# A change to a kernel

A Trainium2 kernel in Tile for eight cores. Each change is traced through the code before it is run; then its result is given, and at the end why.

## The inputs

From the reference program:

~~~python
kernel_name = 'mk_flamingo_gated_d1_seqx_r4_38a899'
~~~

The reference program's inputs, by name, type and shape, before any split over the cores:

~~~text
x: bfloat16 [8, 256, 256]
ctx_512: bfloat16 [8, 256, 128]
g_xattn: bfloat16 [1]
g_ffn: bfloat16 [1]
L0_xattn_Wq: bfloat16 [256, 256]
L0_xattn_bq: bfloat16 [256]
L0_xattn_Wk: bfloat16 [128, 256]
L0_xattn_bk: bfloat16 [256]
L0_xattn_Wv: bfloat16 [128, 256]
L0_xattn_bv: bfloat16 [256]
L0_xattn_Wo: bfloat16 [256, 256]
L0_xattn_bo: bfloat16 [256]
L0_ffn_w1: bfloat16 [8, 256, 704]
L0_ffn_w3: bfloat16 [8, 256, 704]
L0_ffn_w2: bfloat16 [8, 704, 256]
~~~

## The kernel

This version passes the check below.

~~~python
from concourse import mybir
BF = mybir.dt.bfloat16
F32 = mybir.dt.float32
ALU = mybir.AluOpType
ACT = mybir.ActivationFunctionType
GROUPS = [list(range(8))]
EIGHT = ("core_a", "core_b", "hbm")
def input_shard_spec():
    return {
        "x": (EIGHT, None, None),
        "ctx_512": (EIGHT, None, None),
        "L0_ffn_w1": (EIGHT, None, None),
        "L0_ffn_w3": (EIGHT, None, None),
        "L0_ffn_w2": (EIGHT, None, None),
    }
def kernel(tc, ins, outs):
    nc = tc.nc
    with (
        tc.sbuf_pool(name="const", bufs=1) as cp,
        tc.sbuf_pool(name="work", bufs=2) as wp,
        tc.sbuf_pool(name="pt", bufs=4) as ptp,
        tc.psum_pool(name="ps_s", bufs=2) as pss,
        tc.psum_pool(name="ps_m", bufs=4) as psm,
    ):
        x2r = cp.tile([128, 2, 256], BF, name="x2r")
        xcr = cp.tile([128, 2, 256], BF, name="xcr")
        every = cp.tile([64, 16, 2, 256], BF, name="every")
        with tc.manual_schedule():
            body(tc, nc, ins, outs[0], cp, wp, ptp, pss, psm, x2r, xcr, every)
def body(tc, nc, ins, out, cp, wp, ptp, pss, psm, x2r, xcr, every):
    ones = cp.tile([128, 256], BF, name="ones")
    nc.vector.memset(ones[:], 1.0)
    brow = cp.tile([128, 2, 16, 32], BF, name="brow")
    nc.vector.memset(brow[:], 0.0)
    bv_row = cp.tile([128, 256], BF, name="bv_row")
    nc.vector.memset(bv_row[:], 0.0)
    wk_pad = cp.tile([128, 16, 32], BF, name="wk_pad")
    nc.vector.memset(wk_pad[:, :, 16:32], 0.0)
    wo = cp.tile([128, 3, 256], BF, name="wo")
    nc.vector.memset(wo[:, 2, :], 0.0)
    zeros = cp.tile([128, 272], BF, name="zeros")
    nc.vector.memset(zeros[:], 0.0)
    v_aug = cp.tile([128, 2, 16, 17], BF, name="v_aug")
    nc.vector.memset(v_aug[:, :, :, 16:17], 1.0)
    x_sb = cp.tile([128, 2, 256], BF, name="x_sb")
    nc.sync.dma_start(out=x_sb[:], in_=ins["x"][0, :, :].rearrange("(p t) d -> p t d", t=2))
    ctx_sb = cp.tile([128, 2, 128], BF, name="ctx_sb")
    nc.gpsimd.dma_start(out=ctx_sb[:], in_=ins["ctx_512"][0, :, :].rearrange("(p k) c -> p k c", k=2))
    wq_sb = cp.tile([128, 2, 256], BF, name="wq_sb")
    nc.sync.dma_start(out=wq_sb[:], in_=ins["L0_xattn_Wq"][:, :].rearrange("(k p) c -> p k c", p=128))
    wk_sb = cp.tile([128, 256], BF, name="wk_sb")
    nc.scalar.dma_start(out=wk_sb[:], in_=ins["L0_xattn_Wk"][:, :])
    nc.scalar.preload_act_table(ACT.Exp)
    for i, b in ((1, "L0_xattn_bk"), (0, "L0_xattn_bq")):
        nc.sync.dma_start(out=brow[0:1, i, :, 0:16], in_=ins[b][:].unsqueeze(0).rearrange("o (h i) -> o h i", i=16))
    wv_sb = cp.tile([128, 256], BF, name="wv_sb")
    nc.sync.dma_start(out=wv_sb[:], in_=ins["L0_xattn_Wv"][:, :])
    nc.sync.dma_start(out=wo[:, 0:2, :], in_=ins["L0_xattn_Wo"][:, :].rearrange("(k p) o -> p k o", p=128))
    w1_sb = cp.tile([128, 2, 704], BF, name="w1_sb")
    w3_sb = cp.tile([128, 2, 704], BF, name="w3_sb")
    w2_sb = cp.tile([128, 6, 256], BF, name="w2_sb")
    nc.sync.dma_start(out=w1_sb[:], in_=ins["L0_ffn_w1"][0, :, :].rearrange("(k p) f -> p k f", p=128))
    nc.sync.dma_start(out=w3_sb[:], in_=ins["L0_ffn_w3"][0, :, :].rearrange("(k p) f -> p k f", p=128))
    nc.sync.dma_start(out=w2_sb[:, 0:5, :], in_=ins["L0_ffn_w2"][0, 0:640, :].rearrange("(k p) f -> p k f", p=128))
    nc.sync.dma_start(out=w2_sb[0:64, 5, :], in_=ins["L0_ffn_w2"][0, 640:704, :])
    ident = cp.tile([128, 128], BF, name="ident")
    nc.gpsimd.affine_select(
        out=ident[:], in_=ones[:, 0:128], compare_op=ALU.is_equal, fill=0.0, base=0,
        pattern=[[-1, 128]], channel_multiplier=1,
    )
    wq_pad = cp.tile([128, 2, 16, 32], BF, name="wq_pad")
    nc.gpsimd.memset(wq_pad[:, :, :, 16:32], 0.0)
    mhalf = cp.tile([128, 1], F32, name="mhalf")
    nc.gpsimd.memset(mhalf[:], -0.5)
    g_sb = cp.tile([128, 2], BF, name="g_sb")
    nc.gpsimd.dma_start(out=bv_row[0:1, :], in_=ins["L0_xattn_bv"][:].unsqueeze(0))
    nc.gpsimd.dma_start(out=g_sb[:, 0:1], in_=ins["g_xattn"][:].unsqueeze(0).partition_broadcast(128))
    nc.gpsimd.dma_start(out=wo[0:1, 2, :], in_=ins["L0_xattn_bo"][:].unsqueeze(0))
    tg = cp.tile([128, 2], F32, name="tg")
    warm = psm.tile([128, 256], F32, name="warm", tag="m")
    def warm_up(n):
        for _ in range(n):
            nc.tensor.matmul(warm[:], lhsT=ones[:, 0:128], rhs=ones[:], start=True, stop=True)
    warm_up(11)
    def transposed(src, dst, evac):
        n = src.shape[1] // 128
        ps = psm.tile([128, n, 128], BF, name="ps_t", tag="m")
        for k in range(n):
            nc.tensor.transpose(ps[:, k, :], src[:, k * 128:(k + 1) * 128], ident[:])
        evac(out=dst, in_=ps[:])
    def rstd(var, name, eps=1e-5):
        rs = wp.tile([128, 1], F32, name=name)
        nc.gpsimd.tensor_scalar(out=rs[:], in0=var, scalar1=eps, scalar2=None, op0=ALU.add)
        nc.gpsimd.tensor_tensor(out=rs[:], in0=rs[:], in1=mhalf[:], op=ALU.pow)
        return rs
    ctxT = cp.tile([128, 2, 128], BF, name="ctxT")
    kT = cp.tile([128, 4, 256], BF, name="kT")
    qTs = [cp.tile([128, 4, 128], BF, name=f"qT{t}") for t in range(2)]
    mvs = [cp.tile([128, 2], F32, name=f"mv{t}") for t in range(2)]
    xnTs = [cp.tile([128, 2, 128], BF, name=f"xnT{t}") for t in range(2)]
    wk_l = wk_pad[:].rearrange("p h i -> p (h i)")
    wq_l = wq_pad[:].rearrange("p k h i -> p k (h i)")
    b_l = brow[:].rearrange("p b h i -> p b (h i)")
    rss = [None, None]
    def stats(t):
        st = wp.tile([128, 6], F32, name="st")
        nc.vector.bn_stats(out=st[:], in_=x_sb[:, t, :])
        nc.vector.bn_aggr(out=mvs[t][:], in_=st[:])
        rss[t] = rstd(mvs[t][:, 1:2], "rs")
    def normed(t):
        xn = wp.tile([128, 256], BF, name="xn")
        nc.vector.tensor_scalar(out=xn[:], in0=x_sb[:, t, :], scalar1=mvs[t][:, 0:1], scalar2=rss[t][:], op0=ALU.subtract, op1=ALU.mult)
        return xn
    def keys(c2, evac):
        ps = psm.tile([128, 2, 256], F32, name="ps_k", tag="m")
        for cc in range(2):
            c = c2 * 2 + cc
            nc.tensor.matmul(ps[:, cc, :], lhsT=wk_l[:, c * 128:(c + 1) * 128], rhs=ctxT[:], start=True, stop=False)
            nc.tensor.matmul(ps[:, cc, :], lhsT=b_l[:, 1, c * 128:(c + 1) * 128], rhs=ones[:], start=False, stop=True)
        evac(out=kT[:, c2 * 2:c2 * 2 + 2, :], in_=ps[:])
    def queries(t, c2, evac):
        ps = psm.tile([128, 2, 128], F32, name="ps_q", tag="m")
        for cc in range(2):
            c = c2 * 2 + cc
            nc.tensor.matmul(ps[:, cc, :], lhsT=b_l[:, 0, c * 128:(c + 1) * 128], rhs=ones[:, 0:128], start=True, stop=False)
            for k in range(2):
                nc.tensor.matmul(ps[:, cc, :], lhsT=wq_l[:, k, c * 128:(c + 1) * 128], rhs=xnTs[t][:, k, :], start=False, stop=(k == 1))
        evac(out=qTs[t][:, c2 * 2:c2 * 2 + 2, :], in_=ps[:])
    V, A = nc.vector.tensor_copy, nc.scalar.copy
    stats(0)
    nc.vector.tensor_copy(out=wk_pad[:, :, 0:16], in_=wk_sb[:].rearrange("p (h i) -> p h i", i=16))
    transposed(ctx_sb[:].rearrange("p k c -> p (k c)"), ctxT[:], A)
    warm_up(2)
    keys(0, A)
    nc.vector.tensor_copy(out=wq_pad[:, :, :, 0:16], in_=wq_sb[:].rearrange("p k (h i) -> p k h i", i=16))
    xn0 = normed(0)
    transposed(xn0[:], xnTs[0][:], V)
    stats(1)
    keys(1, V)
    queries(0, 0, A)
    xn1 = normed(1)
    def fill(t, n):
        for _ in range(n):
            nc.tensor.matmul(o_pss[t][:], lhsT=zeros[:, 0:128], rhs=zeros[:], start=False, stop=False)
    def values():
        ps = psm.tile([128, 2, 256], F32, name="ps_v", tag="m")
        for k in range(2):
            nc.tensor.matmul(ps[:, k, :], lhsT=ctxT[:, k, :], rhs=wv_sb[:], start=True, stop=False)
            nc.tensor.matmul(ps[:, k, :], lhsT=ones[:, 0:128], rhs=bv_row[:], start=False, stop=True)
        nc.vector.tensor_copy(out=v_aug[:, :, :, 0:16], in_=ps[:].rearrange("p k (h i) -> p k h i", i=16))
    pts = {}
    o_pss = {}
    def scores(n):
        t, c2, jp = n // 4, n // 2 % 2, n % 2
        s_ps = pss.tile([128, 2, 2, 2, 128], F32, name="s_ps", tag="s")
        for cc in range(2):
            for kc in range(2):
                for jj in range(2):
                    j, c = jp * 2 + jj, c2 * 2 + cc
                    nc.tensor.matmul(
                        s_ps[:, jj, cc, kc, :],
                        lhsT=kT[32 * j:32 * j + 16, c, kc * 128:(kc + 1) * 128],
                        rhs=qTs[t][32 * j:32 * j + 16, c, :], start=True, stop=True,
                    )
        pt = ptp.tile([128, 2, 2, 2, 128], BF, name="pt")
        nc.scalar.activation(out=pt[:], in_=s_ps[:], func=ACT.Exp, scale=0.25)
        pts[n] = pt
    def weighted(n, extra=0):
        t, c2, jp = n // 4, n // 2 % 2, n % 2
        if n % 4 == 0:
            o_ps = psm.tile([128, 16, 17], F32, name="o_ps", tag="m")
            nc.tensor.matmul(o_ps[:], lhsT=zeros[:, 0:128], rhs=zeros[:], start=True, stop=False)
            o_pss[t] = o_ps
        o_ps = o_pss[t]
        fill(t, extra)
        for jj in range(2):
            for cc in range(2):
                h = (c2 * 2 + cc) * 4 + jp * 2 + jj
                for kc in range(2):
                    nc.tensor.matmul(
                        o_ps[:, h, :], lhsT=pts[n][:, jj, cc, kc, :], rhs=v_aug[:, kc, h, :],
                        start=False, stop=(n % 4 == 3 and jj == 1 and cc == 1 and kc == 1),
                    )
    def normalise(t):
        o_ps = o_pss[t]
        rl = wp.tile([128, 16], F32, name="rl")
        nc.vector.reciprocal(out=rl[:], in_=o_ps[:, :, 16])
        on = wp.tile([128, 16, 16], BF, name="on")
        nc.vector.tensor_tensor(out=on[:], in0=o_ps[:, :, 0:16], in1=rl[:].unsqueeze(2).to_broadcast([128, 16, 16]), op=ALU.mult)
        oT = wp.tile([128, 2, 128], BF, name="oT")
        transposed(on[:].rearrange("p h i -> p (h i)"), oT[:], nc.vector.tensor_copy)
        return oT
    def project_bias():
        y_ps = psm.tile([128, 256], F32, name="y_ps", tag="m")
        nc.tensor.matmul(y_ps[:], lhsT=ones[:, 0:128], rhs=wo[:, 2, :], start=True, stop=False)
        return y_ps
    def project(t, oT, y_ps):
        for c in range(2):
            nc.tensor.matmul(y_ps[:], lhsT=oT[:, c, :], rhs=wo[:, c, :], start=False, stop=(c == 1))
        x2 = wp.tile([128, 256], BF, name="x2")
        total = wp.tile([128, 1], F32, name="total")
        nc.vector.scalar_tensor_tensor(
            out=x2[:], in0=y_ps[:], scalar=tg[:, 0:1], in1=x_sb[:, t, :], op0=ALU.mult, op1=ALU.add, accum_out=total[:],
        )
        xc = wp.tile([128, 256], BF, name="xc")
        nc.vector.tensor_scalar(out=xc[:], in0=x2[:], scalar1=256.0, scalar2=total[:], op0=ALU.mult, op1=ALU.subtract)
        a = cc_.remote_dma_broadcast_einops(xcr[:, t, :], xc[:], remote_sem=cc_.sems[3 * t], rearrange="R (S i) d -> S (R i) d")
        b = cc_.remote_dma_broadcast_einops(x2r[:, t, :], x2[:], remote_sem=cc_.sems[3 * t + 1], rearrange="R (S i) d -> S (R i) d")
        return a, b
    hs = [cp.tile([128, 768], BF, name=f"h{t}") for t in range(2)]
    F0 = (0, 384)
    FN = (384, 320)
    def ffn_in(t, evac):
        sq = wp.tile([128, 256], BF, name="sq")
        var = wp.tile([128, 1], F32, name="var")
        nc.scalar.activation(out=sq[:], in_=xcr[:, t, :], func=ACT.Square, scale=1.0 / 16.0, accum_out=var[:])
        rs = rstd(var[:], "rsf", 65536e-5)
        xT = wp.tile([128, 2, 128], BF, name="xTf")
        transposed(xcr[:, t, :], xT[:], evac)
        return rs, xT
    def gate(rs):
        scal = wp.tile([128, 1], F32, name="scal")
        nc.gpsimd.tensor_tensor(out=scal[:], in0=rs[:], in1=tg[:, 1:2], op=ALU.mult)
        return scal
    def ffn_up(t, xT):
        ps = [[None, None], [None, None]]
        for q in range(2):
            f0, n = F0[q], FN[q]
            for i, w in enumerate((w1_sb, w3_sb)):
                if q == 0:
                    p = pss.tile([128, 1024], F32, name="gu_ps", tag="s")
                else:
                    p = psm.tile([128, 512], F32, name="gu_ps", tag="m")
                ps[q][i] = p
                for k in range(2):
                    nc.tensor.matmul(p[:, 0:n], lhsT=xT[:, k, :], rhs=w[:, k, f0:f0 + n], start=(k == 0), stop=(k == 1))
        return ps
    def ffn_mid(t, rs, ps):
        h = hs[t]
        for q in range(2):
            f0, n = F0[q], FN[q]
            g_ps, u_ps = ps[q]
            sg = wp.tile([128, 384], BF, name="sg")
            nc.scalar.activation(out=sg[:, 0:n], in_=g_ps[:, 0:n], func=ACT.Silu, scale=rs[:])
            nc.vector.tensor_tensor(out=h[:, f0:f0 + n], in0=sg[:, 0:n], in1=u_ps[:, 0:n], op=ALU.mult)
    def ffn_turn(t):
        hT = wp.tile([128, 6, 128], BF, name="hT")
        for q in range(2):
            transposed(hs[t][:, q * 384:(q + 1) * 384], hT[:, q * 3:q * 3 + 3, :], A if q == 0 else V)
        return hT
    def ffn_out(t, hT, scal):
        f_ps = psm.tile([128, 256], F32, name="f_ps", tag="m")
        for f in range(6):
            nc.tensor.matmul(f_ps[:], lhsT=hT[:, f, :], rhs=w2_sb[:, f, :], start=(f == 0), stop=(f == 5))
        res = wp.tile([128, 256], BF, name="res")
        nc.vector.scalar_tensor_tensor(out=res[:], in0=f_ps[:], scalar=scal[:], in1=x2r[:, t, :], op0=ALU.mult, op1=ALU.add)
        inc = cc_.remote_dma_broadcast_einops(every[:, :, t, :], res[:], remote_sem=cc_.sems[3 * t + 2], repeat="R (b i) d -> S (b R) i d", sizes={"b": 8})
        return inc
    def store(t):
        nc.sync.dma_start(
            out=out[:, :, :].flatten().rearrange("(p i t d) -> t p i d", p=64, i=16, t=2)[t],
            in_=every[:, :, t, :],
        )
    with tc.collective(replica_groups=GROUPS, shared_outs=[xcr[:], x2r[:], every[:]], sems=6) as cc_:
        scores(0)
        scores(1)
        queries(0, 1, V)
        values()
        scores(2)
        transposed(xn1[:], xnTs[1][:], V)
        weighted(0)
        scores(3)
        nc.gpsimd.dma_start(out=g_sb[:, 1:2], in_=ins["g_ffn"][:].unsqueeze(0).partition_broadcast(128))
        nc.scalar.activation(out=tg[:, 0:1], in_=g_sb[:, 0:1], func=ACT.Tanh)
        queries(1, 0, V)
        queries(1, 1, V)
        weighted(1)
        scores(4)
        weighted(2)
        nc.scalar.activation(out=tg[:, 1:2], in_=g_sb[:, 1:2], func=ACT.Tanh)
        scores(5)
        weighted(3)
        nc.gpsimd.memset(w2_sb[64:128, 5, :], 0.0)
        for t in range(2):
            nc.gpsimd.memset(hs[t][:, 704:768], 0.0)
        y_ps = project_bias()
        weighted(4, 2)
        scores(6)
        oT = normalise(0)
        weighted(5, 2)
        scores(7)
        ia, ib = project(0, oT, y_ps)
        weighted(6, 3)
        y_ps = project_bias()
        fill(1, 2)
        weighted(7)
        nc.scalar.preload_act_table(ACT.Silu)
        cc_.wait_inc(cc_.sems[0], ia, acquire=[xcr[:, 0, :]])
        oT = normalise(1)
        rsA, xTA = ffn_in(0, A)
        ja, jb = project(1, oT, y_ps)
        gA = ffn_up(0, xTA)
        scalA = gate(rsA)
        cc_.wait_inc(cc_.sems[1], ib, acquire=[x2r[:, 0, :]])
        ffn_mid(0, rsA, gA)
        cc_.wait_inc(cc_.sems[3], ja, acquire=[xcr[:, 1, :]])
        rsB, xTB = ffn_in(1, V)
        hTA = ffn_turn(0)
        gB = ffn_up(1, xTB)
        inc0 = ffn_out(0, hTA, scalA)
        scalB = gate(rsB)
        ffn_mid(1, rsB, gB)
        hTB = ffn_turn(1)
        cc_.wait_inc(cc_.sems[2], inc0, acquire=[every[:, :, 0, :]])
        cc_.wait_inc(cc_.sems[4], jb, acquire=[x2r[:, 1, :]])
        inc1 = ffn_out(1, hTB, scalB)
        store(0)
        cc_.wait_inc(cc_.sems[5], inc1, acquire=[every[:, :, 1, :]])
    store(1)
~~~

## The check

Each version is built for the chip and then run in the instruction-level simulator with its race detector on. The run must end, and the outputs must be finite and agree with the reference within bounds. A version can fail by a data race, a semaphore race, a deadlock, NaN or inf, wrong values, a read of memory that it has not written, or a refusal by the build. The simulator fills memory that was never written with NaN and refuses most reads of bytes that still belong to an earlier tile. Tile gives a tile its slot at its first write; tiles of one tag take their slots in the order in which the code first writes them, while other ready work may be reordered; a deadlock over slots is found when the kernel is built.

## Change 1, to the kernel above

~~~diff
--- before.py
+++ after.py
@@ -1,10 +1,12 @@
 from concourse import mybir
+from concourse.libnrt import ArmIdentity, get_dma_mask_from_physical
 BF = mybir.dt.bfloat16
 F32 = mybir.dt.float32
 ALU = mybir.AluOpType
 ACT = mybir.ActivationFunctionType
 GROUPS = [list(range(8))]
 EIGHT = ("core_a", "core_b", "hbm")
+PLACE = {a.logical: a.pa for a in (ArmIdentity(k, n=128) for k in range(128))}
 def input_shard_spec():
     return {
         "x": (EIGHT, None, None),
@@ -24,10 +26,10 @@
     ):
         x2r = cp.tile([128, 2, 256], BF, name="x2r")
         xcr = cp.tile([128, 2, 256], BF, name="xcr")
-        every = cp.tile([64, 16, 2, 256], BF, name="every")
+        stages = [nc.dram_tensor(f"stage{t}", [8, 8, 16, 256], BF) for t in range(2)]
         with tc.manual_schedule():
-            body(tc, nc, ins, outs[0], cp, wp, ptp, pss, psm, x2r, xcr, every)
-def body(tc, nc, ins, out, cp, wp, ptp, pss, psm, x2r, xcr, every):
+            body(tc, nc, ins, outs[0], cp, wp, ptp, pss, psm, x2r, xcr, stages)
+def body(tc, nc, ins, out, cp, wp, ptp, pss, psm, x2r, xcr, stages):
     ones = cp.tile([128, 256], BF, name="ones")
     nc.vector.memset(ones[:], 1.0)
     brow = cp.tile([128, 2, 16, 32], BF, name="brow")
@@ -254,14 +256,27 @@
             nc.tensor.matmul(f_ps[:], lhsT=hT[:, f, :], rhs=w2_sb[:, f, :], start=(f == 0), stop=(f == 5))
         res = wp.tile([128, 256], BF, name="res")
         nc.vector.scalar_tensor_tensor(out=res[:], in0=f_ps[:], scalar=scal[:], in1=x2r[:, t, :], op0=ALU.mult, op1=ALU.add)
-        inc = cc_.remote_dma_broadcast_einops(every[:, :, t, :], res[:], remote_sem=cc_.sems[3 * t + 2], repeat="R (b i) d -> S (b R) i d", sizes={"b": 8})
-        return inc
+        send_home(t, res[:], stages[t], cc_.sems[3 * t + 2])
+    def send_home(t, src, stage, sem):
+        for arm in tc.SwitchCoreId([mybir.EngineType.Pool, mybir.EngineType.SP], n=128):
+            me = arm.logical % 8
+            pa = PLACE[arm.logical - me]
+            mask = get_dma_mask_from_physical(arm.pa.phys, pa.phys)
+            cc_.remote_dma(
+                stage[:, me, :, :], src,
+                remote_sem=sem, pid=pa.pnc, routing_id=arm.pa.rid, dma_engine_mask=mask,
+            )
+            if me == 0:
+                cc_.wait_inc(sem, sum(
+                    get_dma_mask_from_physical(PLACE[arm.logical + r].phys, pa.phys).bit_count() for r in range(8)
+                ), acquire=[stage[:]])
+                store(t)
     def store(t):
         nc.sync.dma_start(
             out=out[:, :, :].flatten().rearrange("(p i t d) -> t p i d", p=64, i=16, t=2)[t],
-            in_=every[:, :, t, :],
+            in_=stages[t][:].rearrange("b e i d -> (b e) i d"),
         )
-    with tc.collective(replica_groups=GROUPS, shared_outs=[xcr[:], x2r[:], every[:]], sems=6) as cc_:
+    with tc.collective(replica_groups=GROUPS, shared_outs=[xcr[:], x2r[:], *(st[:] for st in stages)], sems=6) as cc_:
         scores(0)
         scores(1)
         queries(0, 1, V)
@@ -307,13 +322,9 @@
         rsB, xTB = ffn_in(1, V)
         hTA = ffn_turn(0)
         gB = ffn_up(1, xTB)
-        inc0 = ffn_out(0, hTA, scalA)
         scalB = gate(rsB)
         ffn_mid(1, rsB, gB)
+        ffn_out(0, hTA, scalA)
         hTB = ffn_turn(1)
-        cc_.wait_inc(cc_.sems[2], inc0, acquire=[every[:, :, 0, :]])
         cc_.wait_inc(cc_.sems[4], jb, acquire=[x2r[:, 1, :]])
-        inc1 = ffn_out(1, hTB, scalB)
-        store(0)
-        cc_.wait_inc(cc_.sems[5], inc1, acquire=[every[:, :, 1, :]])
-    store(1)
+        ffn_out(1, hTB, scalB)
~~~

### Trace

1. The diff, in order:
 - Import of `ArmIdentity` and `get_dma_mask_from_physical`; module table `PLACE` over 128 logical cores.
 - `every` ([64,16,2,256] bf16, 16 KiB per partition in SBUF) goes; two DRAM tensors `stage0` and `stage1`, [8,8,16,256] bf16, arrive.
 - `ffn_out` no longer broadcasts; it calls `send_home`, which uses sems 2 and 5.
 - `send_home` opens 128 arms on Pool and SP. Each arm sends to its group's core 0; the `me == 0` arm waits and stores.
 - `store` reads `stages[t]`; `shared_outs` lists both stages.
 - At the tail, `ffn_out(0, ...)` moves after `ffn_mid(1, ...)`; the old waits on sems 2 and 5 and both outer `store` calls go.

2. Space. SBUF loses 16 KiB per partition and gains nothing. The stages are 8·8·16·256·2 = 524288 bytes each, in HBM. PSUM pools are unaltered: `s` is two slots of two banks, `m` four of one bank.

3. Does the layout still match? On core S after the exchange `"R (S i) d -> S (R i) d"`, partition p of `res` is (batch b, i) with p = 16b + i, for sequence slice S. The old route put it at row b·8 + S.
 Now core S writes `stage[:, me, :, :]`, so (b, i, d) lands at stage[b, S, i, d]. `"b e i d -> (b e) i d"` gives row b·8 + S again.
 Core 0, p = 0: b = 0, row 0. Core 3, p = 37: b = 2, i = 5, row 19. Core 7, p = 127: b = 7, i = 15, row 63. In `out`, row 19 begins at 19·8192 = 2·65536 + 3·8192, which is batch 2, slice 3. The values match the old ones.

4. Shapes of the DMAs. The store is [64,16,256] on both sides. The send is [8,16,256] from [128,256]: 32768 elements on both sides, in the same order (b, i, d). The SBUF side steps partitions in dim 0 only, and the (b, i) split lies on the DRAM side, where the Trainium skill's DMA page wants blocking to be done. Whether `remote_dma` demands equal ranks is not printed; the element streams agree, so nothing printed makes this wrong.

5. Is every stage byte written before the store reads it? Eight senders write e = 0..7, each covering all b, i and d: 8·32768 = 262144 elements, the whole tensor. Core 0 sends to itself too, since the send precedes `if me == 0`. The slices are disjoint, so no two writes overlap.

6. Does the wait count every sender? Sender r uses the mask `get_dma_mask_from_physical(arm.pa.phys, pa.phys)`. The waiter sums `get_dma_mask_from_physical(PLACE[arm.logical + r].phys, pa.phys).bit_count()` for r = 0..7. With `arm.logical` = 0, `PLACE[0 + r]` is the place of arm r, so source, destination and mask are the same in each term.
 If each mask bit posts one increment, the total is met only when all eight transfers have landed, with none left over. The Trainium skill's DMA page says each participating engine's increment is a strongly ordered write behind its data, so a full sum means landed data. How `remote_dma` turns a mask into increments is not printed, but the sum is built on that rule.

7. Can other increments meet the wait? Sem 3t+2 is 2 for t = 0 and 5 for t = 1. Sems 0 and 3 carry `xc`, 1 and 4 carry `x2`. Each home semaphore has one wait per core and eight senders. On cores 1 to 7 sems 2 and 5 receive nothing, and no wait names them there. A semaphore race does not arise.

8. Removed waits. Sem 2 and 5 waits on `every` guarded only the two stores. Both reappear in the `me == 0` arm, with `acquire=[stage[:]]` ahead of `store(t)`. The sem 4 wait still precedes `ffn_out(1, ...)`, which reads `x2r[:, 1, :]`; the sem 1 wait still precedes `ffn_out(0, ...)`.

9. Can core 0 block something its peers need? In its arm for t = 0, SP or Pool waits for eight sends of tile 0. A peer's send needs `xcr[:, 0]` and `x2r[:, 0]` from core 0, and by program order also tile 1's `xc` on sem 3, since `ffn_in(1)` and `ffn_mid(1)` come first. Core 0's `ja, jb = project(1, ...)` stands well before its `ffn_out(0)`, so those sends are issued before the wait. Its own Pool work for tile 1, `rstd` and `gate(rsB)`, also precedes it. For t = 1 a peer needs nothing that core 0 sends after its first wait. No cycle.

10. Slots of tag `m` after the move. Code order of first writes: ps_t of `ffn_in(1)` (call it slot 0), two of `ffn_turn(0)` (1, 2), two `gu_ps` (3, 0), `f_ps` for t = 0 (1), two ps_t of `ffn_turn(1)` (2, 3), last `f_ps` (0). `ffn_mid` makes no `m` tile, so this order equals the old one. Each reuse waits for a reader already earlier in code: slot 3 for `ffn_mid(1)`, slot 0 for the same. The `s` pair for `ffn_up(1)` waits for `ffn_mid(0)`. No slot deadlock.

11. Work tiles. `res`, `hT` and `scal` are made twice with `bufs=2`; none is overwritten while a send reads it. DVE order alters only in that tile 0's `res` follows `ffn_mid(1)`; it reads `scalA`, `x2r[:, 0, :]` and `f_ps`, all ready.

12. Who writes `out` now? Only cores with `me == 0`. On cores 1 to 7 `out` stays unwritten, where the earlier code stored everywhere. If every core's copy were compared, NaN fill would fail the run. No output placement is printed; the check speaks only of "the outputs". This stays the largest doubt, and no line closes it.

13. Weighing. Layout, counts, waits, slots and blocking order close on the printed lines. The riskiest access is core 0's read of `stages[t]` after remote writes, closed by the `wait_inc` over eight mask counts with `acquire=[stage[:]]`. Left open are the output copies on cores 1 to 7 and then the builder's view of the 3-D to 2-D send. The forecast is a pass, with NaN from unwritten copies as the first alternative and a refusal next.

Verdict before the run: it passes the check (chance of passing: 66 in 100).

### Result

The version passed the check.

## Why change 1 passed

A near version deadlocked:

~~~text
concourse.bass_interp.DeadlockException: Deadlock detected!
 Core 0 deadlocked waiting for Sem103 (collective_2_88), sem=96 is_ge 128 in instruction I-2443
 Core 0 deadlocked waiting for Sem97 (barrier_Pool_Activation_PE_DVE_SP_release), sem=0 is_ge 1 in instruction I-2376
~~~

From that version to this one:

~~~diff
--- before.py
+++ after.py
@@ -268,5 +268,7 @@
             )
             if me == 0:
-                cc_.wait_inc(sem, 128, acquire=[stage[:]])
+                cc_.wait_inc(sem, sum(
+                    get_dma_mask_from_physical(PLACE[arm.logical + r].phys, pa.phys).bit_count() for r in range(8)
+                ), acquire=[stage[:]])
                 store(t)
     def store(t):
~~~

The easiest place to break was the count on which core 0's `store(t)` depends. Each sender's transfer runs only on the engines in `get_dma_mask_from_physical(arm.pa.phys, pa.phys)`, and the change announces the sum of `.bit_count()` over the eight senders' masks. Sender and waiter call the same function on the same pair of places, so the announced total should equal what arrives.

The near version announced a flat 128, that is 8 senders at 16 each. Its run stopped with "sem=96 is_ge 128" on core 0: 32 increments never came. The message names neither the stage nor the send; Sem103 is likely `sems[2]`, by its name collective_2_88. The barrier line is likely a consequence.

The deciding rule comes from the message and the code: a masked remote send does not always post 16. The DMA page's 16 per DMA describes ordinary SWDGE and HWDGE copies, and a constant taken from it disagrees with the 96.

By default `wait_inc` only declares that the semaphore will gain a count: it executes nothing and holds no engine, and the store, which reads `stage[:]`, waits for that count. The individual masks are not printed.

On a chip. No chip run of this version is shown, and a pass in the simulator leaves that open.

The trace in hindsight. The forecast was right. Step 6 decided it, comparing the sender's mask with the term in the sum; the near run's 96 supports it.

Step 7 is false: "Each home semaphore has one wait per core". Only the `me == 0` arm announces a count, as that step's own last lines say. Those lines, that on cores 1 to 7 the two semaphores "receive nothing", hold for the sends alone: the join after the arms pads every arm that announced less up to the largest total.

Step 9 is false: "SP or Pool waits for eight sends of tile 0". `wait_inc` holds no engine; only the store, issued on `nc.sync`, waits, and Pool is not held. Its no-cycle finding stands.

Steps 4 and 6 rested on `remote_dma` behaviour that is not printed. The pass settles, for this checker, the [128,256] to [8,16,256] send, the mask count, and step 12's doubt over unwritten `out` on cores 1 to 7.

To carry over. When a broadcast is replaced by `remote_dma` with an engine mask, check that the announced count is the sum of the bits of each sender's own mask to that destination, not 16 per sender.
